# A change to a kernel

A Trainium2 kernel in raw Bass for eight cores. Each change is traced through the code before it is run; then its result is given, and at the end why.

## The inputs

From the reference program:

~~~python
kernel_name = 'mk_conv_seq_d1_conv_nchw512_6cd7ee'
_drawn_inputs = setup_inputs
def setup_inputs(seed: int = 0):
    np.random.seed(seed)
    _w = jnp.asarray
    def _rec_inputs():
        import jax
        import jax.numpy as jnp
        _gk = jax.random.key(seed)
        x = -9.26e-05 + 0.9999 * jax.random.normal(jax.random.fold_in(_gk, 1), (8, 512, 96, 96), jnp.float32)
        return x
    x = _rec_inputs()
    def _L0_conv_setup():
        import jax, jax.numpy as jnp
        import numpy as np
        C = 512
        CQK = C // 8
        key = jax.random.key(seed)
        ks = jax.random.split(key, 8)
        x = jax.random.normal(ks[0], (8, C, 96, 96), dtype=jnp.float32)
        wq = jax.random.normal(ks[1], (CQK, C), dtype=jnp.float32) * 0.02
        bq = jnp.zeros((CQK,), dtype=jnp.float32)
        wk = jax.random.normal(ks[2], (CQK, C), dtype=jnp.float32) * 0.02
        bk = jnp.zeros((CQK,), dtype=jnp.float32)
        wv = jax.random.normal(ks[3], (C, C), dtype=jnp.float32) * 0.02
        bv = jnp.zeros((C,), dtype=jnp.float32)
        gamma = jnp.ones((1,), dtype=jnp.float32) * 0.5
        return {'x': x, 'wq': wq, 'bq': bq, 'wk': wk, 'bk': bk, 'wv': wv, 'bv': bv, 'gamma': gamma}
    _L0_conv_all = _L0_conv_setup()
    _L0_conv_in = {k: v for k, v in _L0_conv_all.items() if k in ('wq', 'bq', 'wk', 'bk', 'wv', 'bv', 'gamma', )}
    del _L0_conv_all
    return {
        "x": x,
        "L0_conv_wq": _L0_conv_in["wq"],
        "L0_conv_bq": _L0_conv_in["bq"],
        "L0_conv_wk": _L0_conv_in["wk"],
        "L0_conv_bk": _L0_conv_in["bk"],
        "L0_conv_wv": _L0_conv_in["wv"],
        "L0_conv_bv": _L0_conv_in["bv"],
        "L0_conv_gamma": _L0_conv_in["gamma"],
    }
def setup_inputs(seed=0):
    import zlib
    import numpy as np
    out = dict(_drawn_inputs(seed))
    spreads = {'L0_conv_bq': (0.0, 0.299), 'L0_conv_bk': (0.0, 0.8), 'L0_conv_bv': (0.0, 0.1)}
    factors = {}
    for name, (base, spread) in spreads.items():
        noise = np.random.default_rng([zlib.crc32(name.encode()), seed]).standard_normal(out[name].shape)
        drawn = base * np.exp(spread * noise) if base else spread * noise
        out[name] = jnp.asarray(drawn.astype(out[name].dtype))
    for name, factor in factors.items():
        out[name] = (out[name] * factor).astype(out[name].dtype)
    return out
~~~

## The kernel

This version passes the check below.

~~~python
from contextlib import ExitStack
import concourse.bass as bass
from concourse import mybir
ALU = mybir.AluOpType
ACT = mybir.ActivationFunctionType
AX_X = mybir.AxisListType.X
F32 = mybir.dt.float32
F32R = mybir.dt.float32r
P = 128
def build(nc, x_cols, x_pix, x_grp, wqk_t, bqk, wv_t, bv, gamma, out):
    C, W, H = x_cols.shape
    CQK = wqk_t.shape[1] // 2
    KT = C // P
    L = H
    PIX = H * W
    LINES = 4
    UP = LINES * L
    COLS = W // LINES
    ROWS = H // LINES
    UNITS = COLS + ROWS
    KEPT = 4
    TURNED = 6
    AHEAD = 6
    EARLY = 3
    FIRST = 2
    BLOCK = 32
    HALF = P // 2
    SLOTS = 6
    TAIL = 4
    TERMS = 3
    ON_PE = range(W // 4 - 2, W // 4 + 2)
    assert H == W and 2 * CQK == P and C % P == 0 and W % LINES == 0 and UP <= 512 and LINES == KT == 4
    x_blocks = x_grp.rearrange("(k p) g w j -> p k (g w j)", p=P)
    x_col_blocks = x_cols.rearrange("(k p) w h -> p k (w h)", p=P)
    out_blocks = out.rearrange("(k p) g w j -> p k (g w j)", p=P)
    wv_tiles = wv_t.rearrange("(k p) c -> p k c", p=P)
    with ExitStack() as ctx:
        def sb(name, shape, dt=F32, stack=ctx):
            return stack.enter_context(nc.sbuf_tensor(name, shape, dt))
        def ps(name):
            return ctx.enter_context(nc.psum_tensor(name, [P, 512], F32))
        def sem(name):
            return ctx.enter_context(nc.semaphore(name))
        with ExitStack() as columns_only:
            wqk_hi = sb("wqk_hi", [P, KT, P], F32R, columns_only)
            x_hi = sb("x_hi", [P, KT, UP], F32R, columns_only)
            x_lo = sb("x_lo", [P, KT, UP], F32R, columns_only)
            arrivals = sb("arrivals", [P, KT * C], F32, columns_only)
            probs_turned_odd = sb("probs_turned_odd", [P, LINES, L], F32, columns_only)
            x_turned_more = sb("x_turned_more", [P, TURNED - KEPT, C], F32, columns_only)
            wqk_lo = sb("wqk_lo", [P, KT, P], F32R, columns_only)
        wv_hi = sb("wv_hi", [P, KT, C], F32R)
        wv_lo = sb("wv_lo", [P, KT, C], F32R)
        y_hi = sb("y_hi", [P, KT, UP], F32R)
        y_lo = sb("y_lo", [P, KT, UP], F32R)
        beyond_columns = sb("beyond_columns", [P, KT * C + UP + 2 * C - 2 * KT * UP])
        ident = beyond_columns[0:L, 0:L]
        wv_raw = arrivals[:, :].rearrange("p (k c) -> p k c", k=KT)
        y = sb("y", [P, KT, PIX])
        qk = sb("qk", [P, PIX])
        wqk_raw = y[:, 0, (EARLY + 1) * UP:(EARLY + 1) * UP + KT * P].rearrange("p (k c) -> p k c", k=KT)
        x_early = [None] + [y[:, :, t * UP:(t + 1) * UP] for t in range(1, EARLY + 1)]
        k_line = sb("k_line", [P, UP])
        qk_line = sb("qk_line", [P, UP])
        x_turned = sb("x_turned", [P, KEPT, C])
        probs = sb("probs", [L, LINES, L])
        probs_turned_even = sb("probs_turned_even", [P, LINES, L])
        small = sb("small", [P, 2 + 2 * KT + 3 * LINES])
        bqk_col = small[:, 0:1]
        gamma_col = small[:, 1:2]
        bv_col = small[:, 2:2 + KT]
        bias_col = small[:, 2 + KT:2 + 2 * KT]
        neg_max, row_sum, row_inv = [
            small[0:L, 2 + 2 * KT + LINES * n:2 + 2 * KT + LINES * (n + 1)] for n in range(3)]
        def chunk(t, k):
            return (t if t == 0 else t - EARLY) * KT + k
        def chunk_at(n):
            return (0 if n < KT else n // KT + EARLY), n % KT
        x_slots = ([arrivals[:, s * UP:(s + 1) * UP] for s in range(SLOTS - 1)] + [qk_line[:, :]]
                   + [qk[:, (COLS - TAIL + s) * UP:(COLS - TAIL + s + 1) * UP] for s in range(TAIL)])
        x_slot, chunk_before = [], []
        filled = [-1] * len(x_slots)
        for n in range((COLS - EARLY) * KT):
            free = range(len(x_slots)) if chunk_at(n)[0] <= COLS - TAIL else range(SLOTS)
            s = min(free, key=lambda s: filled[s])
            x_slot.append(s)
            chunk_before.append(filled[s])
            filled[s] = n
        v_ps = [ps("v_ps%d" % m) for m in range(KT)]
        y_ps = [ps("y_ps0"), ps("y_ps1"), ps("y_ps2")]
        score_banks = [ps("score_bank"), v_ps[1]]
        qk_ps = [bank[:, 0:UP] for bank in (v_ps[0], y_ps[2])]
        score_ps = [bank[0:L, 0:UP].rearrange("h (j g) -> h j g", j=LINES) for bank in score_banks]
        place = [u % 2 if u <= COLS else 0 for u in range(UNITS)]
        scores_of = [score_ps[n] for n in place]
        on_top = [1 if n and u < ON_PE[0] else 0 for u, n in enumerate(place)]
        pixel_rows = [[slice(0, L), slice(P - L, P)][n] for n in on_top]
        summed_rows = [[slice(0, L), slice(0, P)][n] for n in on_top]
        turned_of = [[probs_turned_even, probs_turned_odd][n] for n in place]
        def unit_before(u):
            return next((n for n in range(u - 1, -1, -1) if place[n] == place[u]), None)
        y_bank = [[y_ps[0], y_ps[1], v_ps[2], v_ps[3]][line % 4] if line < W else y_ps[line % 3]
                  for line in range(W + H)]
        def line_before(line):
            return next((n for n in range(line - 1, -1, -1) if y_bank[n] is y_bank[line]), None)
        def turned_slot(line):
            return line % TURNED if line < W + LINES else line % KEPT
        def turned_line_before(line):
            return next((n for n in range(line - 1, -1, -1) if turned_slot(n) == turned_slot(line)), None)
        def turned_fills(line):
            return sum(turned_slot(n) == turned_slot(line) for n in range(line + 1))
        def x_turned_of(line):
            slot = turned_slot(line)
            return x_turned[:, slot, :] if slot < KEPT else x_turned_more[:, slot - KEPT, :]
        def y_tile(line):
            return y_bank[line][:, 0:KT * L].rearrange("p (k g) -> p k g", k=KT)
        def y_by_group(line):
            return y_bank[line][:, 0:KT * L].rearrange("p (k g j) -> p k g j", k=KT, j=LINES)
        wqk_in, small_in = sem("wqk_in"), sem("small_in")
        wv_in = [sem("wv_in%d" % k) for k in range(KT)]
        x_arrived = [sem("x_arrived%d" % s) for s in range(SLOTS + TAIL)]
        x_early_in = [None] + [[sem("x_early_in%d_%d" % (t, k)) for k in range(KT)] for t in range(1, EARLY + 1)]
        turned_in = [sem("turned_in%d" % n) for n in range(TURNED)]
        rest_in = [sem("rest_in0"), sem("rest_in1")]
        out_stored = sem("out_stored")
        x_hi_used, proj_done = sem("x_hi_used"), sem("proj_done")
        scores_done, mix_done = sem("scores_done"), sem("mix_done")
        y_used, v_done = sem("y_used"), sem("v_done")
        wv_hi_done = sem("wv_hi_done")
        x_hi_done, qk_out, exp_done, row_staged, y_hi_done = (
            sem("x_hi_done"), sem("qk_out"), sem("exp_done"), sem("row_staged"), sem("y_hi_done"))
        wqk_hi_done, wqk_lo_done = sem("wqk_hi_done"), sem("wqk_lo_done")
        first_x_lo_done, bias_done = sem("first_x_lo_done"), sem("bias_done")
        pad_zeroed = sem("pad_zeroed")
        max_done, inv_done, probs_done, turn_done = (
            sem("max_done"), sem("inv_done"), sem("probs_done"), sem("turn_done"))
        ident_ones, ident_made, turned_in_bank = sem("ident_ones"), sem("ident_made"), sem("turned_in_bank")
        column_staged, out_done = sem("column_staged"), sem("out_done")
        odd_y_out, y_out = sem("odd_y_out"), sem("y_out")
        def y_taken(line):
            if line < W:
                return (odd_y_out if line % 2 else y_out), line // 2 + 1
            return y_out, W // 2 + line - W + 1
        wv_lo_done = sem("wv_lo_done")
        x_lo_done, y_lo_done = sem("x_lo_done"), sem("y_lo_done")
        def x_split(t, k):
            if t < FIRST:
                return first_x_lo_done, t * KT + k + 1
            return x_lo_done, (t - FIRST) * KT + k + 1
        def x_of(t, k):
            return x_early[t][:, k, :] if 1 <= t <= EARLY else x_slots[x_slot[chunk(t, k)]]
        def group(g):
            return slice(g * UP, (g + 1) * UP)
        def y_column(line):
            return y[:, :, :].rearrange("p k (g w j) -> p k g w j", w=W, j=LINES)[:, :, :, line, :]
        def y_row(row):
            return y[:, :, group(row // LINES)].rearrange("p k (w j) -> p k w j", j=LINES)[:, :, :, row % LINES]
        def by_rows(t, g):
            return t.rearrange("p (w h) -> p h w", h=H)[:, g * LINES:(g + 1) * LINES, :]
        block = ctx.enter_context(nc.Block())
        @block.sync
        def _(sp):
            def load_x(t, k):
                n = chunk(t, k)
                if chunk_before[n] >= 0:
                    sp.wait_ge(*x_split(*chunk_at(chunk_before[n])))
                sp.dma_start(x_slots[x_slot[n]], x_col_blocks[:, k, t * UP:(t + 1) * UP])\
                  .then_inc(x_arrived[x_slot[n]], 16)
            def load_early_x(t, k):
                sp.dma_start(x_early[t][:, k, :], x_col_blocks[:, k, t * UP:(t + 1) * UP])\
                  .then_inc(x_early_in[t][k], 16)
            def load_turned(line):
                if turned_line_before(line) is not None:
                    sp.wait_ge(mix_done, turned_line_before(line) + 1)
                pixels = x_pix[:, line, :] if line < W else x_pix[line - W, :, :]
                sp.dma_start(x_turned_of(line)[pixel_rows[line // LINES], :], pixels).then_inc(turned_in[turned_slot(line)], 16)
            def load_wv(k):
                sp.wait_ge(*x_split(COLS - 1, KT - 1))
                sp.dma_start(wv_raw[:, k, :], wv_tiles[:, k, :]).then_inc(wv_in[k], 16)
            def load_rest(g):
                sp.wait_ge(y_lo_done, (g + 1) * KT)
                sp.dma_start(y[:, :, group(g)], x_blocks[:, :, group(g)]).then_inc(rest_in[g % 2], 16)
            sp.dma_start(wqk_raw, wqk_t.rearrange("(k p) c -> p k c", p=P)).then_inc(wqk_in, 16)
            for k in range(KT):
                load_x(0, k)
            for k in range(KT - 1):
                load_early_x(1, k)
            sp.dma_start(bqk_col, bqk).then_inc(small_in, 16)
            sp.dma_start(bv_col, bv).then_inc(small_in, 16)
            sp.dma_start(gamma_col, gamma.to_broadcast([P, 1])).then_inc(small_in, 16)
            load_early_x(1, KT - 1)
            for k in range(KT):
                load_early_x(2, k)
            for n in range(LINES):
                load_early_x(3, n)
                load_turned(n)
            for n in range(LINES, TURNED):
                load_turned(n)
            for t in range(EARLY + 1, AHEAD):
                for k in range(KT):
                    load_x(t, k)
            for t in range(COLS):
                for j in range(LINES):
                    load_turned(t * LINES + j + TURNED)
                    if t + AHEAD < COLS - 2:
                        load_x(t + AHEAD, j)
                    elif COLS - 2 <= t + AHEAD - 1 < COLS:
                        load_x(t + AHEAD - 1, j)
                    if (COLS - 4) * LINES + 2 <= t * LINES + j < (COLS - 3) * LINES + 2:
                        load_wv(t * LINES + j - ((COLS - 4) * LINES + 2))
            for line in range(COLS * LINES + TURNED, (COLS + 2) * LINES):
                load_turned(line)
            for g in range(ROWS):
                if COLS + g + 2 < UNITS:
                    for j in range(LINES):
                        load_turned((COLS + g + 2) * LINES + j)
                if g == 0:
                    load_rest(0)
                for m in range(KT):
                    if m % 2 == 1 or g == ROWS - 1:
                        ms = slice(m, m + 1) if g == ROWS - 1 else slice(m - 1, m + 1)
                        sp.wait_ge(out_done, g * KT + m + 1)
                        sp.dma_start(out_blocks[:, ms, group(g)], y[:, ms, group(g)]).then_inc(out_stored, 16)
                if g < ROWS - 1:
                    load_rest(g + 1)
            sp.wait_ge(out_stored, 16 * (2 * (ROWS - 1) + KT))
        @block.tensor
        def _(pe):
            def project_hi(t, k):
                if t >= 2 and k == 0:
                    pe.wait_ge(qk_out, t - 1)
                for n, w in enumerate([wqk_hi, wqk_lo]):
                    if t == 0 and k == 0:
                        pe.wait_ge([wqk_hi_done, wqk_lo_done][n], 1)
                    if n == 0:
                        pe.wait_ge(x_hi_done, t * KT + k + 1)
                    mm = pe.matmul(qk_ps[t % 2], w[:, k, :], x_hi[:, k, :], start=(k == 0 and n == 0), stop=False)
                mm.then_inc(x_hi_used, 1)
            def project_lo(t, k):
                pe.wait_ge(*x_split(t, k))
                pe.matmul(qk_ps[t % 2], wqk_hi[:, k, :], x_lo[:, k, :], start=False, stop=(k == KT - 1))\
                  .then_inc(proj_done, 1)
            def project(t, ks=range(KT)):
                for k in ks:
                    project_hi(t, k)
                    project_lo(t, k)
            def scores(u):
                if u == 0:
                    pe.wait_ge(pad_zeroed, 1)
                if unit_before(u) is not None:
                    pe.wait_ge(turn_done if unit_before(u) in ON_PE else probs_done, unit_before(u) + 1)
                if u < COLS:
                    pe.wait_ge(column_staged, u + 1)
                else:
                    pe.wait_ge(row_staged, u - COLS + 1)
                for j in range(LINES):
                    line = slice(j * L, (j + 1) * L)
                    q_over_k = qk[:, (u * LINES + j) * L:(u * LINES + j + 1) * L] if u < COLS else qk_line[:, line]
                    mm = pe.matmul(scores_of[u][:, j, :], q_over_k, k_line[:, line], start=True, stop=True)
                mm.then_inc(scores_done, 1)
            def turn(u):
                if u == ON_PE[0]:
                    pe.wait_ge(ident_made, 1)
                pe.wait_ge(probs_done, u + 1)
                for j in range(LINES):
                    mm = pe.transpose(scores_of[u][:, j, :], probs[:, j, :], ident)
                mm.then_inc(turned_in_bank, 1)
            def mix(u, j):
                line = u * LINES + j
                rows = summed_rows[u]
                if u == 1 and j == 0:
                    pe.wait_ge(pad_zeroed, 3)
                if j == 0:
                    pe.wait_ge(turn_done, u + 1)
                pe.wait_ge(turned_in[turned_slot(line)], turned_fills(line) * 16)
                if line_before(line) is not None:
                    pe.wait_ge(*y_taken(line_before(line)))
                for k in range(KT):
                    for low in range(0, P, HALF):
                        mm = pe.matmul(y_tile(line)[low:low + HALF, k, :],
                                       x_turned_of(line)[rows, k * P + low:k * P + low + HALF],
                                       turned_of[u][rows, j, :], start=True, stop=True)
                mm.then_inc(mix_done, 1)
            def values(g, k, m):
                if g == 0 and m == 0:
                    pe.wait_ge(wv_hi_done, k + 1)
                    pe.wait_ge(wv_lo_done, k + 1)
                if k == 0 and g >= 1:
                    pe.wait_ge(out_done, (g - 1) * KT + m + 1)
                for n, (w, ys) in enumerate([(wv_hi, y_hi), (wv_lo, y_hi), (wv_hi, y_lo)]):
                    if m == 0 and n == 0:
                        pe.wait_ge(y_hi_done, g * KT + k + 1)
                    if m == 0 and n == TERMS - 1:
                        pe.wait_ge(y_lo_done, g * KT + k + 1)
                    mm = pe.matmul(v_ps[m][:, 0:UP], w[:, k, m * P:(m + 1) * P], ys[:, k, :],
                                   start=(k == 0 and n == 0), stop=(k == KT - 1 and n == TERMS - 1))
                if k == KT - 1:
                    mm.then_inc(v_done, 1)
                elif m == KT - 1:
                    mm.then_inc(y_used, 1)
            project(0)
            project(1, range(0, 2))
            scores(0)
            project(1, range(2, KT))
            project(2)
            for j in range(LINES):
                mix(0, j)
                if j == 0:
                    scores(1)
                else:
                    project(3, [j - 1])
            scores(2)
            project(3, [KT - 1])
            mix(1, 0)
            project(4, [0])
            mix(1, 1)
            project(4, range(1, KT))
            scores(3)
            mix(1, 2)
            mix(1, 3)
            for t in range(2, COLS):
                if t < COLS - 1:
                    scores(t + 2)
                if t + 3 < COLS:
                    for k in range(KT):
                        project_hi(t + 3, k)
                    for k in range(KT):
                        project_lo(t + 3, k)
                if t + 1 in ON_PE:
                    turn(t + 1)
                for j in range(LINES):
                    mix(t, j)
            scores(COLS + 1)
            for j in range(LINES):
                mix(COLS, j)
            turn(COLS + 1)
            for g in range(ROWS - 1):
                u = COLS + g + 1
                for k in range(KT):
                    for m in range(KT):
                        values(g, k, m)
                    if k == 0:
                        if u + 1 < UNITS:
                            scores(u + 1)
                        for j in range(LINES):
                            mix(u, j)
            for m in range(KT):
                for k in range(KT):
                    values(ROWS - 1, k, m)
        @block.scalar
        def _(act):
            def split_x(t, k):
                if 1 <= t <= EARLY:
                    act.wait_ge(x_early_in[t][k], 16)
                else:
                    n = chunk(t, k)
                    act.wait_ge(x_arrived[x_slot[n]], x_slot[:n + 1].count(x_slot[n]) * 16)
                if t >= 1:
                    act.wait_ge(x_hi_used, (t - 1) * KT + k + 1)
                    act.wait_ge(*x_split(t - 1, k))
                act.copy(x_hi[:, k, :], x_of(t, k)).then_inc(x_hi_done, 1)
            def take_qk(t):
                act.wait_ge(proj_done, (t + 1) * KT)
                act.activation(qk[:, t * UP:(t + 1) * UP], qk_ps[t % 2], ACT.Identity, bias=bqk_col).then_inc(qk_out, 1)
            def take_column(line):
                act.wait_ge(mix_done, line + 1)
                if line == 1:
                    act.wait_ge(*x_split(EARLY, KT - 1))
                act.copy(y_column(line), y_by_group(line)).then_inc(odd_y_out, 1)
            def split_wv(k):
                act.wait_ge(wv_in[k], 16)
                act.wait_ge(proj_done, COLS * KT)
                act.activation(wv_hi[:, k, :], wv_raw[:, k, :], ACT.Copy, scale=gamma_col).then_inc(wv_hi_done, 1)
            def stage_q(g):
                if g == 0:
                    act.wait_ge(*x_split(COLS - 1, KT - 1))
                    act.wait_ge(qk_out, COLS)
                else:
                    act.wait_ge(scores_done, COLS + g)
                act.copy(qk_line[:, :].rearrange("p (j w) -> p j w", w=W), by_rows(qk[:, :], g))
            def stage_k(g):
                act.wait_ge(scores_done, COLS + g)
                act.copy(k_line[0:CQK, :].rearrange("p (j w) -> p j w", w=W), by_rows(qk[CQK:P, :], g))\
                   .then_inc(row_staged, 1)
            def exps(u):
                act.wait_ge(max_done, u + 1)
                for j in range(LINES):
                    e = act.activation(scores_of[u][:, j, :], scores_of[u][:, j, :], ACT.Exp, bias=neg_max[:, j:j + 1],
                                       accum_out=row_sum[:, j:j + 1])
                e.then_inc(exp_done, 1)
                if u != COLS + 1 and COLS <= u < UNITS - 1:
                    stage_q(u + 1 - COLS)
                    stage_k(u + 1 - COLS)
            def split_y(g, k):
                act.wait_ge(*y_taken(W + (g + 1) * LINES - 1))
                if g >= 1 and k < KT - 1:
                    act.wait_ge(y_used, (g - 1) * (KT - 1) + k + 1)
                elif g >= 1:
                    act.wait_ge(v_done, g * KT)
                else:
                    act.wait_ge(wv_lo_done, min(k + 2, KT))
                act.copy(y_hi[:, k, :], y[:, k, group(g)]).then_inc(y_hi_done, 1)
            for t in range(4):
                for k in range(KT):
                    if t == 1 and k == KT - 1:
                        act.wait_ge(small_in, 16 * 3)
                        take_qk(0)
                    split_x(t, k)
                    if t == 2 and k == 1:
                        exps(0)
                if t == 2:
                    take_qk(1)
                if t == 3:
                    take_qk(2)
                    exps(1)
            for t in range(COLS):
                if t == 0:
                    for k in range(KT):
                        split_x(t + 4, k)
                        if k == 1:
                            take_column(1)
                    take_qk(t + 3)
                    exps(t + 2)
                elif t == 1:
                    take_column(t * LINES - 1)
                    take_qk(t + 3)
                    split_x(t + 4, 0)
                    exps(t + 2)
                    take_column(t * LINES + 1)
                    for k in range(1, KT):
                        split_x(t + 4, k)
                else:
                    take_column(t * LINES - 1)
                    if t == COLS - 3:
                        stage_k(0)
                    if t < COLS - 1:
                        exps(t + 2)
                    if t + 3 < COLS:
                        take_qk(t + 3)
                    if t == COLS - 4:
                        stage_q(0)
                    if t + 4 < COLS:
                        split_x(t + 4, 0)
                    take_column(t * LINES + 1)
                    for k in range(1, KT):
                        if t + 4 < COLS:
                            split_x(t + 4, k)
                if t == COLS - 2:
                    split_wv(0)
                    split_wv(1)
            take_column(W - 1)
            exps(COLS + 1)
            split_y(0, 0)
            stage_q(2)
            stage_k(2)
            split_wv(2)
            split_y(0, 1)
            split_wv(3)
            split_y(0, 2)
            split_y(0, 3)
            for g in range(ROWS):
                u = COLS + g + 1
                if u + 1 < UNITS:
                    exps(u + 1)
                for k in range(KT):
                    if g + 1 < ROWS:
                        split_y(g + 1, k)
        @block.vector
        def _(dve):
            def split_x(t, k):
                dve.wait_ge(x_hi_done, t * KT + k + 1)
                if t >= 1:
                    dve.wait_ge(proj_done, (t - 1) * KT + k + 1)
                dve.tensor_tensor(x_lo[:, k, :], x_of(t, k), x_hi[:, k, :].bitcast(F32), ALU.subtract)\
                    .then_inc(first_x_lo_done, 1)
            def stage_column(t):
                dve.wait_ge(qk_out, t + 1)
                if t >= 1:
                    dve.wait_ge(scores_done, t)
                dve.tensor_copy(k_line[0:CQK, :], qk[CQK:P, t * UP:(t + 1) * UP]).then_inc(column_staged, 1)
            def row_max(u):
                dve.wait_ge(scores_done, u + 1)
                dve.tensor_reduce(neg_max, scores_of[u], AX_X, ALU.max, negate=True).then_inc(max_done, 1)
            def divide(u):
                dve.wait_ge(exp_done, u + 1)
                dve.reciprocal(row_inv, row_sum).then_inc(inv_done, 1)
                dve.wait_ge(inv_done, u + 1)
                if u >= 1:
                    dve.wait_ge(turn_done, u)
                dve.tensor_tensor(probs[:, :, :], scores_of[u],
                                  row_inv.rearrange("h (j o) -> h j o", o=1).to_broadcast([L, LINES, L]),
                                  ALU.mult).then_inc(probs_done, 1)
            def turn(u):
                if unit_before(u) is not None:
                    dve.wait_ge(mix_done, (unit_before(u) + 1) * LINES)
                if u in ON_PE:
                    dve.wait_ge(turned_in_bank, u - ON_PE[0] + 1)
                    dve.tensor_copy(turned_of[u][0:L, :, :], scores_of[u]).then_inc(turn_done, 1)
                    return
                dve.wait_ge(probs_done, u + 1)
                for a in range(0, L, BLOCK):
                    for b in range(0, L, BLOCK):
                        to = pixel_rows[u].start + b
                        d = dve.transpose(turned_of[u][to:to + BLOCK, :, a:a + BLOCK],
                                          probs[a:a + BLOCK, :, b:b + BLOCK])
                d.then_inc(turn_done, 1)
            def take_column(line):
                dve.wait_ge(mix_done, line + 1)
                if line == 0:
                    dve.wait_ge(*x_split(EARLY, KT - 1))
                dve.tensor_copy(y_column(line), y_by_group(line)).then_inc(y_out, 1)
            def split_wv(k):
                dve.wait_ge(wv_hi_done, k + 1)
                if k == KT - 1:
                    dve.wait_ge(wv_lo_done, 1)
                dve.scalar_tensor_tensor(out=wv_lo[:, k, :], in0=wv_raw[:, k, :], scalar=gamma_col,
                                         in1=wv_hi[:, k, :].bitcast(F32), op0=ALU.mult, op1=ALU.subtract)\
                   .then_inc(wv_lo_done, 1)
            def add_row(line):
                if line == W:
                    dve.wait_ge(*y_taken(W - 2))
                    dve.wait_ge(*y_taken(W - 1))
                dve.wait_ge(mix_done, line + 1)
                row = y_row(line - W)
                dve.tensor_tensor(row, y_tile(line), row, ALU.add).then_inc(y_out, 1)
            def take_output(g, m):
                if m == 0:
                    dve.wait_ge(rest_in[g % 2], (g // 2 + 1) * 16)
                dve.wait_ge(v_done, g * KT + m + 1)
                rest = y[:, m, group(g)]
                dve.scalar_tensor_tensor(out=rest, in0=v_ps[m][:, 0:UP], scalar=bias_col[:, m:m + 1], in1=rest,
                                         op0=ALU.add, op1=ALU.add).then_inc(out_done, 1)
            dve.wait_ge(wqk_in, 16)
            dve.tensor_copy(wqk_hi[:, :, :], wqk_raw).then_inc(wqk_hi_done, 1)
            dve.wait_ge(wqk_hi_done, 1)
            dve.tensor_tensor(wqk_lo[:, :, :], wqk_raw, wqk_hi[:, :, :].bitcast(F32), ALU.subtract)\
                .then_inc(wqk_lo_done, 1)
            for t in range(FIRST):
                for k in range(KT):
                    if t == 1 and k == KT - 1:
                        stage_column(0)
                    split_x(t, k)
            row_max(0)
            dve.wait_ge(small_in, 16 * 3)
            dve.tensor_scalar(bias_col, bv_col, gamma_col, 2.0, ALU.mult, ALU.mult).then_inc(bias_done, 1)
            divide(0)
            turn(0)
            stage_column(1)
            row_max(1)
            stage_column(2)
            divide(1)
            for t in range(COLS):
                if t >= 2:
                    take_column(t * LINES - 2)
                    if t < COLS - 1:
                        row_max(t + 2)
                turn(t + 1)
                if t == 0:
                    take_column(0)
                if t == 0:
                    row_max(t + 2)
                if t < 2:
                    stage_column(t + 3)
                if t == 1:
                    row_max(t + 2)
                if t == COLS - 1:
                    split_wv(0)
                take_column(t * LINES if t >= 1 else 2)
                if t == COLS - 1:
                    split_wv(1)
                if 2 <= t < COLS - 3:
                    stage_column(t + 3)
                if t < COLS - 1:
                    divide(t + 2)
            take_column(W - 2)
            row_max(COLS + 1)
            for j in range(LINES):
                add_row(W + j)
            divide(COLS + 1)
            turn(COLS + 1)
            split_wv(2)
            split_wv(3)
            dve.wait_ge(bias_done, 1)
            for g in range(ROWS):
                u = COLS + g + 1
                if u + 1 < UNITS:
                    row_max(u + 1)
                if u < UNITS:
                    for j in range(LINES):
                        add_row(u * LINES + j)
                if u + 1 < UNITS:
                    divide(u + 1)
                    turn(u + 1)
                for m in range(KT):
                    take_output(g, m)
        @block.gpsimd
        def _(pool):
            def split_x(t, k):
                pool.wait_ge(x_hi_done, t * KT + k + 1)
                pool.wait_ge(proj_done, (t - 1) * KT + k + 1)
                pool.tensor_tensor(x_lo[:, k, :], x_of(t, k), x_hi[:, k, :].bitcast(F32), ALU.subtract)\
                    .then_inc(x_lo_done, 1)
            def split_y(g, k):
                pool.wait_ge(y_hi_done, g * KT + k + 1)
                if g == 0 and k == 0:
                    pool.wait_ge(mix_done, (COLS + 1) * LINES)
                pool.tensor_tensor(y_lo[:, k, :], y[:, k, group(g)], y_hi[:, k, :].bitcast(F32), ALU.subtract)\
                    .then_inc(y_lo_done, 1)
            pool.memset(k_line[CQK:P, :], 0.0).then_inc(pad_zeroed, 1)
            pool.memset(probs_turned_odd[0:P - L, :, :], 0.0).then_inc(pad_zeroed, 1)
            pool.memset(x_turned_more[0:P - L, :, :], 0.0).then_inc(pad_zeroed, 1)
            pool.wait_ge(pad_zeroed, 3)
            for t in range(FIRST, COLS):
                for k in range(KT):
                    split_x(t, k)
            pool.wait_ge(proj_done, COLS * KT)
            pool.memset(ident, 1.0).then_inc(ident_ones, 1)
            pool.wait_ge(ident_ones, 1)
            pool.affine_select(ident, ident, [[-1, L]], ALU.is_equal, 0.0, base=0, channel_multiplier=1)\
                .then_inc(ident_made, 1)
            for g in range(ROWS):
                for k in range(KT):
                    split_y(g, k)
def kernel(x, L0_conv_wq, L0_conv_bq, L0_conv_wk, L0_conv_bk, L0_conv_wv, L0_conv_bv, L0_conv_gamma):
    import numpy as np
    import concourse.bacc as bacc
    from concourse.bass_utils import run_bass_kernel_spmd
    x = np.ascontiguousarray(x)
    cores, C = x.shape[0], x.shape[1]
    H, W = x.shape[2], x.shape[3]
    by_group = x.reshape(cores, C, H // 4, 4, W).transpose(0, 1, 2, 4, 3)
    images = [{"x_cols": np.ascontiguousarray(x[b].transpose(0, 2, 1)),
               "x_pix": np.ascontiguousarray(x[b].transpose(1, 2, 0)),
               "x_grp": np.ascontiguousarray(by_group[b])} for b in range(cores)]
    shared = {
        "wqk_t": np.ascontiguousarray(np.concatenate([L0_conv_wq, L0_conv_wk]).T),
        "bqk": np.concatenate([L0_conv_bq, L0_conv_bk]).reshape(P, 1),
        "wv_t": np.ascontiguousarray(np.asarray(L0_conv_wv).T),
        "bv": np.ascontiguousarray(np.asarray(L0_conv_bv).reshape(C // P, P).T),
        "gamma": np.asarray(L0_conv_gamma).reshape(1, 1),
    }
    nc = bacc.Bacc("TRN2", target_bir_lowering=False, num_devices=cores, dynamic_dma_scratch_size=64)
    args = [nc.dram_tensor(n, a.shape, mybir.dt.from_np(a.dtype), kind="ExternalInput").ap()
            for n, a in {**images[0], **shared}.items()]
    out = nc.dram_tensor("out", by_group.shape[1:], F32, kind="ExternalOutput").ap()
    build(nc, *args, out)
    r = run_bass_kernel_spmd(nc, [{**image, **shared} for image in images], core_ids=list(range(cores)))
    outs = np.stack([r.results[b]["out"] for b in range(cores)])
    return np.ascontiguousarray(outs.transpose(0, 1, 2, 4, 3).reshape(x.shape))
~~~

## The check

Each version is built for the chip and then run in the instruction-level simulator with its race detector on. The run must end, and the outputs must be finite and agree with the reference within bounds. A version can fail by a data race, a semaphore race, a deadlock, NaN or inf, wrong values, a read of memory that it has not written, or a refusal by the build. The simulator fills memory that was never written with NaN and refuses most reads of bytes that still belong to an earlier tile.

## Change 1, to the kernel above

~~~diff
--- before.py
+++ after.py
@@ -21,6 +21,8 @@
     KEPT = 4
     TURNED = 6
     AHEAD = 6
+    LAST = 4
+    LAST_FROM = W - 10
     EARLY = 3
     FIRST = 2
     BLOCK = 32
@@ -43,19 +45,21 @@
             return ctx.enter_context(nc.semaphore(name))
         with ExitStack() as columns_only:
             wqk_hi = sb("wqk_hi", [P, KT, P], F32R, columns_only)
+            wqk_lo = sb("wqk_lo", [P, KT, P], F32R, columns_only)
             x_hi = sb("x_hi", [P, KT, UP], F32R, columns_only)
             x_lo = sb("x_lo", [P, KT, UP], F32R, columns_only)
             arrivals = sb("arrivals", [P, KT * C], F32, columns_only)
             probs_turned_odd = sb("probs_turned_odd", [P, LINES, L], F32, columns_only)
             x_turned_more = sb("x_turned_more", [P, TURNED - KEPT, C], F32, columns_only)
-            wqk_lo = sb("wqk_lo", [P, KT, P], F32R, columns_only)
         wv_hi = sb("wv_hi", [P, KT, C], F32R)
+        with ExitStack() as wv_only:
+            wv_raw = sb("wv_raw", [P, KT, C], F32, wv_only)
         wv_lo = sb("wv_lo", [P, KT, C], F32R)
         y_hi = sb("y_hi", [P, KT, UP], F32R)
         y_lo = sb("y_lo", [P, KT, UP], F32R)
         beyond_columns = sb("beyond_columns", [P, KT * C + UP + 2 * C - 2 * KT * UP])
         ident = beyond_columns[0:L, 0:L]
-        wv_raw = arrivals[:, :].rearrange("p (k c) -> p k c", k=KT)
+        x_turned_last = arrivals[:, :].rearrange("p (n c) -> p n c", c=C)
         y = sb("y", [P, KT, PIX])
         qk = sb("qk", [P, PIX])
         wqk_raw = y[:, 0, (EARLY + 1) * UP:(EARLY + 1) * UP + KT * P].rearrange("p (k c) -> p k c", k=KT)
@@ -81,11 +85,20 @@
         x_slot, chunk_before = [], []
         filled = [-1] * len(x_slots)
         for n in range((COLS - EARLY) * KT):
-            free = range(len(x_slots)) if chunk_at(n)[0] <= COLS - TAIL else range(SLOTS)
+            t = chunk_at(n)[0]
+            free = ([3, 4, 5, 9] if t == COLS - 1 else [0, 1, 2, 8] if t == COLS - 2 else
+                    [s for s in range(len(x_slots)) if s < SLOTS or t <= COLS - TAIL + s - SLOTS])
             s = min(free, key=lambda s: filled[s])
             x_slot.append(s)
             chunk_before.append(filled[s])
             filled[s] = n
+        turned_slots, slot_line = [], [-1] * (TURNED + LAST)
+        for line in range(W + H):
+            free = (range(KEPT) if line >= W + LINES else
+                    range(TURNED + LAST) if line >= LAST_FROM else range(TURNED))
+            s = min(free, key=lambda s: slot_line[s])
+            turned_slots.append(s)
+            slot_line[s] = line
         v_ps = [ps("v_ps%d" % m) for m in range(KT)]
         y_ps = [ps("y_ps0"), ps("y_ps1"), ps("y_ps2")]
         score_banks = [ps("score_bank"), v_ps[1]]
@@ -104,14 +117,19 @@
         def line_before(line):
             return next((n for n in range(line - 1, -1, -1) if y_bank[n] is y_bank[line]), None)
         def turned_slot(line):
-            return line % TURNED if line < W + LINES else line % KEPT
+            return turned_slots[line]
         def turned_line_before(line):
             return next((n for n in range(line - 1, -1, -1) if turned_slot(n) == turned_slot(line)), None)
         def turned_fills(line):
             return sum(turned_slot(n) == turned_slot(line) for n in range(line + 1))
         def x_turned_of(line):
             slot = turned_slot(line)
+            if slot >= TURNED:
+                return x_turned_last[:, slot - TURNED, :]
             return x_turned[:, slot, :] if slot < KEPT else x_turned_more[:, slot - KEPT, :]
+        def last_chunk_under(slot):
+            low = (slot - TURNED) * C
+            return max(filled[s] for s in range(SLOTS - 1) if s * UP < low + C and (s + 1) * UP > low)
         def y_tile(line):
             return y_bank[line][:, 0:KT * L].rearrange("p (k g) -> p k g", k=KT)
         def y_by_group(line):
@@ -120,7 +138,7 @@
         wv_in = [sem("wv_in%d" % k) for k in range(KT)]
         x_arrived = [sem("x_arrived%d" % s) for s in range(SLOTS + TAIL)]
         x_early_in = [None] + [[sem("x_early_in%d_%d" % (t, k)) for k in range(KT)] for t in range(1, EARLY + 1)]
-        turned_in = [sem("turned_in%d" % n) for n in range(TURNED)]
+        turned_in = [sem("turned_in%d" % n) for n in range(TURNED + LAST)]
         rest_in = [sem("rest_in0"), sem("rest_in1")]
         out_stored = sem("out_stored")
         x_hi_used, proj_done = sem("x_hi_used"), sem("proj_done")
@@ -172,10 +190,12 @@
             def load_turned(line):
                 if turned_line_before(line) is not None:
                     sp.wait_ge(mix_done, turned_line_before(line) + 1)
+                elif turned_slot(line) >= TURNED:
+                    sp.wait_ge(*x_split(*chunk_at(last_chunk_under(turned_slot(line)))))
                 pixels = x_pix[:, line, :] if line < W else x_pix[line - W, :, :]
                 sp.dma_start(x_turned_of(line)[pixel_rows[line // LINES], :], pixels).then_inc(turned_in[turned_slot(line)], 16)
             def load_wv(k):
-                sp.wait_ge(*x_split(COLS - 1, KT - 1))
+                sp.wait_ge(proj_done, COLS * KT)
                 sp.dma_start(wv_raw[:, k, :], wv_tiles[:, k, :]).then_inc(wv_in[k], 16)
             def load_rest(g):
                 sp.wait_ge(y_lo_done, (g + 1) * KT)
@@ -199,17 +219,21 @@
             for t in range(EARLY + 1, AHEAD):
                 for k in range(KT):
                     load_x(t, k)
-            for t in range(COLS):
+            for t in range((LAST_FROM - TURNED) // LINES):
                 for j in range(LINES):
                     load_turned(t * LINES + j + TURNED)
                     if t + AHEAD < COLS - 2:
                         load_x(t + AHEAD, j)
                     elif COLS - 2 <= t + AHEAD - 1 < COLS:
                         load_x(t + AHEAD - 1, j)
-                    if (COLS - 4) * LINES + 2 <= t * LINES + j < (COLS - 3) * LINES + 2:
-                        load_wv(t * LINES + j - ((COLS - 4) * LINES + 2))
-            for line in range(COLS * LINES + TURNED, (COLS + 2) * LINES):
+            for line in range(LAST_FROM, (COLS + 2) * LINES):
                 load_turned(line)
+                if line == LAST_FROM + LAST - 1:
+                    load_wv(0)
+                    load_wv(1)
+                elif line == W - 1:
+                    load_wv(2)
+                    load_wv(3)
             for g in range(ROWS):
                 if COLS + g + 2 < UNITS:
                     for j in range(LINES):
@@ -397,8 +421,6 @@
                     act.wait_ge(y_used, (g - 1) * (KT - 1) + k + 1)
                 elif g >= 1:
                     act.wait_ge(v_done, g * KT)
-                else:
-                    act.wait_ge(wv_lo_done, min(k + 2, KT))
                 act.copy(y_hi[:, k, :], y[:, k, group(g)]).then_inc(y_hi_done, 1)
             for t in range(4):
                 for k in range(KT):
@@ -511,8 +533,6 @@
                 dve.tensor_copy(y_column(line), y_by_group(line)).then_inc(y_out, 1)
             def split_wv(k):
                 dve.wait_ge(wv_hi_done, k + 1)
-                if k == KT - 1:
-                    dve.wait_ge(wv_lo_done, 1)
                 dve.scalar_tensor_tensor(out=wv_lo[:, k, :], in0=wv_raw[:, k, :], scalar=gamma_col,
                                          in1=wv_hi[:, k, :].bitcast(F32), op0=ALU.mult, op1=ALU.subtract)\
                    .then_inc(wv_lo_done, 1)
~~~

### Trace

1. Hunks in order.
 - Constants LAST=4 and LAST_FROM=86 are added.
 - `wqk_lo` moves from the end of `columns_only` to second place. `wv_raw` becomes a tensor in its own stack, freed before `wv_lo`. `x_turned_last` is a view of `arrivals`.
 - The x slot choice changes, and `turned_slots` is now a table over ten slots.
 - `x_turned_of` and `last_chunk_under` serve slots 6 to 9, and `turned_in` grows to ten semaphores.
 - `load_turned` gains a wait, and `load_wv` now waits for `proj_done`.
 - The SP loop is shortened, and wv loads follow lines 89 and 95.
 - `split_y` and the vector `split_wv` each lose a wait on `wv_lo_done`.

2. Byte map per partition, before. KT=4, UP=384, C=512, L=96. The old order of `columns_only` gives wqk_hi 0-2048, x_hi 2048-8192, x_lo 8192-14336, arrivals 14336-22528, probs_turned_odd 22528-24064, x_turned_more 24064-28160, wqk_lo 28160-30208. The stack then closes and the next tensors take the same bytes: wv_hi 0-8192, wv_lo 8192-16384, y_hi 16384-22528, y_lo 22528-28672. `beyond_columns` has 2048+384+1024-3072 = 384 words, 28672-30208. The removed waits confirm this map: old wv_raw k=0 (14336-16384) lay under wv_lo k=3, which is what `if k == KT - 1` guarded.

3. Byte map, after. wqk_hi 0-2048, wqk_lo 2048-4096, x_hi 4096-10240, x_lo 10240-16384, arrivals 16384-24576, probs_turned_odd 24576-26112, x_turned_more 26112-30208. Over them lie wv_hi 0-8192, wv_raw and wv_lo both 8192-16384, y_hi 16384-22528, y_lo 22528-28672, beyond_columns 28672-30208. The total is unchanged, so space is not a concern.

4. Do wv_raw and wv_lo on the same bytes break the subtraction? Block k of `wv_lo` is written by the instruction that reads block k of `wv_raw` at the same addresses, element for element. ScalarE's read of block k comes first through `wv_hi_done`, k+1. The loads wait `proj_done` 96, by which point x_hi and x_lo have been consumed. With the raw weights off y_hi's bytes, the removed waits have nothing left to guard.

5. Turned slots by hand. Lines 0 to 85 cycle through six slots: 80→2, 81→3, 82→4, 83→5, 84→0, 85→1. Lines 86 to 89 take slots 6 to 9. Then 90→2, 91→3, 92→4, 93→5, 94→0, 95→1, 96 to 99→6 to 9. Line 100 on is confined to slots 0 to 3. Slot 5 is therefore live for lines 83 and 93; it is `x_turned_more[:, 1, :]`, bytes 28160-30208.

6. What else lies in 28160-30208? `ident = beyond_columns[0:L, 0:L]` is bytes 28672-29056 on partitions 0-95. Before the change those bytes belonged to wqk_lo, dead once `proj_done` reached 96, which is exactly what `pool.wait_ge(proj_done, COLS * KT)` protected. Now they are words 128 to 223 of turned slot 5. The wait on `proj_done` says nothing about the mixes that read lines 83 and 93 from slot 5.

7. Does anything else order the ident writes against line 83? PE at t=20 runs `scores(22)`, then `project_hi` and `project_lo` of 23, which bring `proj_done` to 96, then `mix(20, 0)` to `mix(20, 3)`. `mix(20, 3)` reads line 83 from slot 5, all 512 columns on the summed rows. Pool may run `pool.memset(ident, 1.0)` as soon as `proj_done` is 96, while those mixes are still to come. The mix waits on `turn_done`, `turned_in` and `y_taken`; Pool waits on neither `mix_done` nor `turned_in` before the memset. Unit 20 is even, so its rows are 0-95, the very partitions of ident. The read and the write are unordered.

8. Does the later fill of slot 5 fare better? `load_turned(93)` waits `mix_done` 84, that is, the end of `mix(20, 3)`. PE's only `ident_made` wait is in `turn(22)`, at t=21, after that mix. So the DMA of line 93 into partitions 0-95 is not ordered with the memset or the `affine_select`. It is also unordered with the reads of ident by `turn(22)`, and `turn(23)` to `turn(25)` would transpose with pixels instead of an identity. Wrong values would follow even where timing hides the first overlap.

9. New slots over `arrivals`. Slot 6 covers words 0-511, x slots 0 and 1; slot 7 covers x slots 1 and 2; slot 8 x slots 2 and 3; slot 9 x slot 4. `sp.wait_ge(*x_split(*chunk_at(...)))` waits for the newest chunk beneath, after which both readers are done. Lines 86 and 87 (unit 21) sum 128 rows; rows 0-31 there hold old finite x against zeroed rows of `probs_turned_odd`. Words 1920-2047, never written by x, fall in slot 9, whose lines 89 and 99 use rows 0-95 only.

10. x slots and SP order. t=22 uses 0, 1, 2, 8 and t=23 uses 3, 4, 5, 9; slots 8 and 9 are qk groups 22 and 23, each rewritten by `take_qk` only after its own projection. The loop runs t=0 to 19, lines 6 to 85, and issues x columns up to 23 by t=18. `load_wv(0)` after line 89 waits `proj_done` 96, which PE reaches with lines up to 79 mixed; no cycle appears.

11. y_hi and y_lo over the new slots. `split_y(0, 0)` waits for line 99 to be taken, and `split_y` on Pool waits `mix_done` 100, so slots 4 to 9 are finished. y_lo ends at 28672, just short of ident.

12. Weighing. The moved `wqk_lo` puts ident onto a live turned slot. Pool's writes against PE's read of line 83, and the DMA of line 93 against ident, are unordered by any semaphore on every schedule; wrong values are the later consequence. The forecast is a data race reported by the detector.

Verdict before the run: it fails with a data race (chance of passing: 4 in 100).

### Result

The version failed with a data race.

~~~text
RaceCondition: Single-core race (core 0)
WRITE(beyond_columns) without proper synchronization with prior op WRITE(x_turned_more) that updates turned_in5 to 224, but this WRITE only waited on turned_in5 >= 208. The prior op is SDMA packets on HWDGE queue of SP (qSPDynamicHW) engines 0,1,2,3,4,5,6,7,8,9,10,11,12,13,14,15 (#183 on engine 0).
Prior Instruction I-387 :  SP DMACopy wait:S[mix_done]>=78 out=[dt.float32@x_turned_more_set+512:[[1024, 96], [1, 512]]] in=[dt.float32@x_pix_set+42496:[[49152, 96], [1, 512]]] queue=qSPDynamicHW mode=Copy oob_is_err=True cce_op=AluOpType.bypass single_packet=False ant_dge_precooked=True  update:S[turned_in5]+=16
Current Instruction I-7855 :  PL Memset wait:S[proj_done]>=96 out=[dt.float32@beyond_columns_set:[[384, 96], [1, 96]]] mode=Const constant=1065353216  update:S[ident_ones]++1
~~~

## Trying a fix

Steps 6 to 8 found it. I-7855 is `pool.memset(ident, 1.0)`, waiting only for `proj_done` 96. I-387 fills `turned_in5` to 224: line 83, slot 5. One repair puts the memset after that line's mix and allows no later fill of slot 5.

~~~diff
--- before.py
+++ after.py
@@ -96,5 +96,5 @@
         for line in range(W + H):
             free = (range(KEPT) if line >= W + LINES else
-                    range(TURNED + LAST) if line >= LAST_FROM else range(TURNED))
+                    [s for s in range(TURNED + LAST) if s != TURNED - 1] if line >= LAST_FROM else range(TURNED))
             s = min(free, key=lambda s: slot_line[s])
             turned_slots.append(s)
@@ -635,4 +635,5 @@
                     split_x(t, k)
             pool.wait_ge(proj_done, COLS * KT)
+            pool.wait_ge(mix_done, max(n for n in range(W + H) if turned_slot(n) == TURNED - 1) + 1)
             pool.memset(ident, 1.0).then_inc(ident_ones, 1)
             pool.wait_ge(ident_ones, 1)
~~~

Slot 5 ends with line 83, and Pool waits for `mix_done` 84, which PE reaches before `turn(22)` needs `ident_made`. Lines 93 and 94 now take slots 0 and 1, 95 to 98 take 6 to 9, and 99 takes 2. Line 103 then waits for the mix of 99, which needs no later load, so no cycle forms. Space is unchanged. A fault hidden behind the first remains the main risk. Chance of passing: 87 in 100.

The patched version passed the check.

The run confirms that both edits together clear the report and show no further fault in the simulator; neither edit was run alone, and the patched version was not run on a chip. The patch cures the fault: the memset now follows the mix of line 83, and slot 5 is not filled again. It gives up slot 5 for lines 86 to 99, and line 103's load waits for the mix of line 99 instead of 95. No other place needs mending.

## Why change 1 failed

The rule comes from code and message: bytes that another engine reuses need a wait covering their last users. In the original kernel the bytes of `ident` lay under `wqk_lo`, whose last use `pool.wait_ge(proj_done, COLS * KT)` covered.

A chip could be harmed too: ones can replace pixels before PE reads them, or pixels the identity. The Trainium skill's page "DMA: Bandwidth & Descriptors" says that only the full count on a DMA's completion semaphore shows that its data has landed, and in the failing version nothing that Pool waits for before the memset covers line 83's count.

The trace in hindsight. Steps 6 and 7 decided it. The trace paired the memset with PE's read of line 83 and with line 93's DMA. The message pairs it with line 83's own DMA write, which step 7's remark that Pool waits on neither `mix_done` nor `turned_in` also covers. One clause of step 8 says too much: that `turn(23)` to `turn(25)` would transpose with pixels. PE first waits for line 93 in `mix(23, 1)`, after `turn(24)`, so `turn(23)` and `turn(24)` are as unordered with that DMA as `turn(22)` is. Only `turn(25)` surely follows it, and it reads pixels only if the DMA does not land before Pool's writes. If the DMA lands before them, `mix(23, 1)` reads the identity in place of pixels, so step 8's forecast of wrong values still holds.

The second overlap, line 93's fill over ident, is absent from the patched version, where that line takes slot 0. The pass also supports steps 4 and 9 on in-place `wv_lo` and on slots 6 to 9 over `arrivals`, as far as the simulator shows; slot 9 there holds lines 89 and 98.

To carry over. When tensors are reordered in a stack whose bytes later tensors reuse, recompute which old tensor lies under each later one, and check that the later writer's wait covers that tensor's last load and read.
